# A change to a kernel

A Trainium2 kernel in Tile for eight cores. Each change is traced through the code before it is run; then its result is given, and at the end why.

## The inputs

From the reference program:

~~~python
kernel_name = 'mk_sandwich_d1_jaxref_r8_26acef'
~~~

The reference program's inputs, by name, type and shape, before any split over the cores:

~~~text
L0_attn_x: bfloat16 [4, 1024, 128]
L0_attn_Wq: bfloat16 [128, 128]
L0_attn_bq: bfloat16 [128]
L0_attn_Wk: bfloat16 [128, 128]
L0_attn_bk: bfloat16 [128]
L0_attn_Wv: bfloat16 [128, 128]
L0_attn_bv: bfloat16 [128]
L0_attn_Wo: bfloat16 [128, 128]
L0_attn_bo: bfloat16 [128]
L0_attn_rel_key: bfloat16 [256, 8]
L0_ffn_w1_w: bfloat16 [512, 128]
L0_ffn_w1_s: bfloat16 [512]
L0_ffn_w2_w: bfloat16 [512, 128]
L0_ffn_w2_s: bfloat16 [512]
L0_ffn_h1_w: bfloat16 [512, 512]
L0_ffn_h1_s: bfloat16 [512]
L0_ffn_h2_w: bfloat16 [512, 512]
L0_ffn_h2_s: bfloat16 [512]
L0_ffn_w3_w: bfloat16 [128, 512]
L0_ffn_w3_s: bfloat16 [128]
~~~

## The kernel

This version passes the check below. Lines that stand in the diff are not repeated here, as marked.

~~~python
# ... lines 1 to 3 stand in the diff
import concourse.tile as tile
# ... lines 5 to 339 stand in the diff
        ov = out[:, :, :].rearrange("b (k c h a) e -> b c a h k e", k=4, c=2, h=2, a=64)
        for b in range(4):
            for c in range(2):
                eng = nc.sync if c == 0 else nc.scalar
                for h in range(2):
                    eng.dma_start(
# ... lines 346 to 353 stand in the diff
~~~

## The check

Each version is built for the chip and then run in the instruction-level simulator with its race detector on. The run must end, and the outputs must be finite and agree with the reference within bounds. A version can fail by a data race, a semaphore race, a deadlock, NaN or inf, wrong values, a read of memory that it has not written, or a refusal by the build. The simulator fills memory that was never written with NaN and refuses most reads of bytes that still belong to an earlier tile. Tile gives a tile its slot at its first write; tiles of one tag take their slots in the order in which the code first writes them, while other ready work may be reordered; a deadlock over slots is found when the kernel is built.

## Change 1, to the kernel above

~~~diff
--- before.py
+++ after.py
@@ -1,3 +1,4 @@
+import contextlib
 import numpy as np
 import ml_dtypes
 import concourse.bass as bass
@@ -5,335 +6,422 @@
 from concourse import mybir
 from concourse.kernels.custom_comms.mesh import tile_mesh_allgather_device
 FP32 = mybir.dt.float32
+I32 = mybir.dt.int32
 BF16 = mybir.dt.bfloat16
 ACT = mybir.ActivationFunctionType
 ALU = mybir.AluOpType
 SCALE = 8 ** -0.5
 EPS = 1e-5
 TW = 440
+NEG = -1e30
+MAGIC = 0x5F3759DF
+C_ID = 0
+C_EDGE = 128
+C_HM = C_EDGE + 16
+C_DM = C_HM + 8
+C_CM = C_DM + 16
+C_I2 = C_CM + 192
+C_PM = C_I2 + 64
+C_RR = C_PM + 2
+C_W = C_RR + 1024
 def input_shard_spec():
     return {"L0_attn_x": (("core_a", "core_b"), None, None)}
 def _consts():
     p = np.arange(128)
-    ident = (p[:, None] == p[None, :])
-    causal = (p[:, None] <= p[None, :])
-    im = (7 - (p % 64) // 8)[:, None] == np.arange(8)[None, :]
+    q, d = p // 64, p % 8
+    ident = p[:, None] == p[None, :]
+    c = np.arange(128)[None, :]
+    rr = np.concatenate([(q[:, None] == c // 64) & (7 - i == (c % 64) // 8) & (c % 8 == d[:, None]) for i in range(8)], axis=1)
+    e, pp, i2 = p // 64, (p // 8) % 8, p % 8
+    cc = np.arange(8)[None, :]
+    lo = (e[:, None] == 0) & (pp[:, None] == np.maximum(cc - 8 + i2[:, None], 0))
+    hi = (e[:, None] == 1) & (pp[:, None] == cc + i2[:, None])
     hm = ((p // 8) % 8)[:, None] == np.arange(8)[None, :]
-    dm = (p % 8)[:, None] == np.arange(8)[None, :]
-    return np.concatenate([ident, causal, im, hm, dm], axis=1).astype(ml_dtypes.bfloat16)
+    dm = d[:, None] == (np.arange(16) % 8)[None, :]
+    a = p % 64
+    cm = np.where(np.arange(192)[None, :] - 64 > a[:, None], NEG, 0.0)
+    i2m = a[:, None] == np.arange(64)[None, :]
+    pm = ((p // 8) % 2)[:, None] == np.arange(2)[None, :]
+    parts = [ident, lo, hi, hm, dm, cm, i2m, pm, rr]
+    return np.concatenate([np.asarray(t, np.float32) for t in parts], axis=1).astype(ml_dtypes.bfloat16)
 def kernel(tc, ins, outs):
     nc = tc.nc
     x = ins["L0_attn_x"]
+    rel = ins["L0_attn_rel_key"]
     out = outs[0]
     cst = nc.inline_tensor(_consts(), name="cst")
-    pid = nc.partition_id()
-    r = pid % 2
-    import contextlib
     with contextlib.ExitStack() as st:
         cp = st.enter_context(tc.tile_pool(name="cp", bufs=1))
         wk = st.enter_context(tc.tile_pool(name="wk", bufs=4))
         lgp = st.enter_context(tc.tile_pool(name="lgp", bufs=3, space=bass.MemoryType.PSUM))
+        msp = st.enter_context(tc.tile_pool(name="msp", bufs=1, space=bass.MemoryType.PSUM))
         avp = st.enter_context(tc.tile_pool(name="avp", bufs=1, space=bass.MemoryType.PSUM))
-        msp = st.enter_context(tc.tile_pool(name="msp", bufs=1, space=bass.MemoryType.PSUM))
-        drp = st.enter_context(tc.tile_pool(name="drp", bufs=1, space=bass.MemoryType.DRAM))
         def ct(shape, dt, name):
             return cp.tile(shape, dt, name=name)
+        def lg_tile(name):
+            return lgp.tile([128, 2, 512], FP32, name=name, tag="lg")
+        msb = msp.tile([128, 2, 256], FP32, name="msb")
+        avb = avp.tile([128, 2, 8, 17], FP32, name="avb")
+        ms_next = [0]
+        def ms_tile(shape, dt, name):
+            half = msb[:, ms_next[0], :]
+            ms_next[0] = 1 - ms_next[0]
+            if dt == BF16:
+                half = half.bitcast(BF16)
+            n = int(np.prod(shape[1:]))
+            v = half[0:shape[0], 0:n]
+            return v.rearrange("p (a b) -> p a b", a=shape[1]) if len(shape) == 3 else v
         xt = ct([128, 8, 128], BF16, "xt")
         xv = x[0].rearrange("(n p) e -> p n e", p=128)
-        nc.sync.dma_start(out=xt[:, 0:4, :], in_=xv[:, 0:4, :])
-        zraw = ct([8, 256], BF16, "zraw")
-        rel = ins["L0_attn_rel_key"]
-        nc.scalar.dma_start(out=zraw[:], in_=rel[:, :].rearrange("p d -> d p"), allow_slow_non_contiguous=True)
-        C = ct([128, 280], BF16, "C")
-        nc.sync.dma_start(out=C[:], in_=cst[:, :])
-        W = {}
-        for nm in ("Wk", "Wq", "Wv"):
-            W[nm] = ct([128, 128], BF16, nm)
-            nc.sync.dma_start(out=W[nm][:], in_=ins["L0_attn_" + nm][:, :])
+        C = ct([128, C_RR], BF16, "C")
+        W = {nm: ct([128, 128], BF16, nm) for nm in ("Wk", "Wq", "Wv", "Wo")}
+        def ldw(eng, nm):
+            eng.dma_start(out=W[nm][:], in_=ins["L0_attn_" + nm][:, :])
+        T = ct([128, TW], BF16, "T")
+        nc.gpsimd.memset(T[:], 0.0)
+        nc.sync.dma_start(out=xt[:, 0:2, :], in_=xv[:, 0:2, :])
+        nc.scalar.dma_start(out=C[:], in_=cst[:, 0:C_RR])
+        ldw(nc.sync, "Wq")
+        ldw(nc.scalar, "Wk")
+        RR = ct([128, 8, 128], BF16, "RR")
+        nc.scalar.dma_start(out=RR[:].rearrange("p i c -> p (i c)"), in_=cst[:, C_RR:C_W])
+        cols = ct([128, 8], BF16, "cols")
+        def col(i, src, eng):
+            eng.dma_start(out=cols[:, i:i + 1], in_=src)
+            return cols[:, i:i + 1]
+        def vec(nm):
+            return ins[nm][:].rearrange("(p o) -> p o", o=1)
+        bqc = col(0, vec("L0_attn_bq"), nc.gpsimd)
+        bkc = col(1, vec("L0_attn_bk"), nc.gpsimd)
+        r0c = col(2, bass.AP(tensor=rel, offset=0, ap=[[0, 16], [1, 8], [1, 1]]), nc.gpsimd)
+        A = ct([128, 2, 2, 64], BF16, "A")
+        nc.sync.dma_start(out=xt[:, 2:4, :], in_=xv[:, 2:4, :])
+        nc.sync.dma_start(out=A[:, 0], in_=bass.AP(tensor=rel, offset=0, ap=[[8, 128], [0, 2], [1, 64]]))
+        nc.sync.dma_start(out=A[0:120, 1], in_=bass.AP(tensor=rel, offset=1024, ap=[[8, 120], [0, 2], [1, 64]]))
+        Eg = ct([128, 8], BF16, "Eg")
+        nc.gpsimd.dma_start(out=Eg[0:64, :], in_=bass.AP(tensor=rel, offset=0, ap=[[8, 8], [0, 8], [1, 8]]))
+        nc.gpsimd.dma_start(out=Eg[64:128, :], in_=bass.AP(tensor=rel, offset=1984, ap=[[8, 8], [0, 8], [1, 8]]))
+        ldw(nc.scalar, "Wv")
         nc.sync.dma_start(out=xt[:, 4:8, :], in_=xv[:, 4:8, :])
-        ident = C[:, 0:128]
-        imask = C[:, 256:264]
-        hmask = C[:, 264:272]
-        dmask = C[:, 272:280]
-        cm = ct([128, 64], BF16, "cm")
-        nc.scalar.dma_start(out=cm[:], in_=cst[:, bass.ds(r * 64 + 128, 64)])
-        def col(name, src):
-            t = ct([128, 1], BF16, name)
-            nc.gpsimd.dma_start(out=t[:], in_=src)
-            return t
-        bkc = col("bkc", ins["L0_attn_bk"][:].rearrange("(p o) -> p o", o=1))
-        bqc = col("bqc", ins["L0_attn_bq"][:].rearrange("(p o) -> p o", o=1))
-        r0c = ct([128, 1], BF16, "r0c")
-        nc.gpsimd.dma_start(out=r0c[:], in_=bass.AP(tensor=rel, offset=0, ap=[[0, 16], [1, 8], [1, 1]]))
-        bqB = ct([128, 128], BF16, "bqB")
-        nc.gpsimd.dma_start(out=bqB[:], in_=bass.AP(tensor=ins["L0_attn_bq"], offset=0, ap=[[0, 128], [1, 128]]))
-        bvc = col("bvc", ins["L0_attn_bv"][:].rearrange("(p o) -> p o", o=1))
-        bob = ct([128, 128], BF16, "bob")
-        nc.gpsimd.dma_start(out=bob[:], in_=bass.AP(tensor=ins["L0_attn_bo"], offset=0, ap=[[0, 128], [1, 128]]))
-        Wo = ct([128, 128], BF16, "Wo")
-        nc.sync.dma_start(out=Wo[:], in_=ins["L0_attn_Wo"][:, :])
-        WoP = ct([64, 2, 128], BF16, "WoP")
-        wov = ins["L0_attn_Wo"][:, :].rearrange("(c q d) e -> q c d e", c=8, q=2, d=8)
-        for q in range(2):
-            nc.sync.dma_start(out=WoP[:, q, :], in_=wov[q].rearrange("c d e -> (c d) e")) if False else [
-                nc.sync.dma_start(
-                    out=WoP[:, q, :],
-                    in_=bass.AP(tensor=ins["L0_attn_Wo"], offset=q * 8 * 128, ap=[[16 * 128, 8], [128, 8], [1, 128]]),
-                )
-            ]
+        ldw(nc.sync, "Wo")
+        pid = nc.partition_id()
+        r = pid % 2
+        ident = C[:, C_ID:C_ID + 128]
+        hmask = C[:, C_HM:C_HM + 8]
+        dmask = C[:, C_DM:C_DM + 16]
+        bvc = col(3, vec("L0_attn_bv"), nc.gpsimd)
+        s3c = col(4, vec("L0_ffn_w3_s"), nc.gpsimd)
+        bor = ct([1, 2, 128], BF16, "bor")
+        nc.gpsimd.dma_start(out=bor[:, 0, :], in_=ins["L0_attn_bo"][:].rearrange("(o e) -> o e", o=1))
         xo = ct([128, 4, 128], BF16, "xo")
         xov = x[0].rearrange("(k c h a) e -> c h a k e", k=4, c=2, h=2, a=64)
         for c in range(2):
-            nc.scalar.dma_start(out=xo[64 * c:64 * c + 64, :, :], in_=xov[c, bass.ds(r, 1)].rearrange("h a k e -> (h a) k e"))
-        w1n = ct([128, 4, 128], BF16, "w1n")
-        w2n = ct([128, 4, 128], BF16, "w2n")
-        h1n = ct([128, 4, 512], BF16, "h1n")
-        h2n = ct([128, 4, 512], BF16, "h2n")
+            nc.gpsimd.dma_start(out=xo[64 * c:64 * c + 64, :, :], in_=xov[c, bass.ds(r, 1)].rearrange("h a k e -> (h a) k e"))
+        wn = {}
+        sc = {}
+        for nm, wd in (("w1", 128), ("w2", 128), ("h1", 512), ("h2", 512)):
+            wn[nm] = ct([128, 4, wd], BF16, nm + "n")
+            nc.sync.dma_start(out=wn[nm][:], in_=ins["L0_ffn_" + nm + "_w"][:, :].rearrange("(p a) i -> p a i", a=4))
+            sc[nm] = ct([128, 4], BF16, nm + "s")
+            nc.gpsimd.dma_start(out=sc[nm][:], in_=ins["L0_ffn_" + nm + "_s"][:].rearrange("(p a) -> p a", a=4))
         w3n = ct([128, 512], BF16, "w3n")
-        for t, nm in ((w1n, "w1_w"), (w2n, "w2_w"), (h1n, "h1_w"), (h2n, "h2_w")):
-            nc.sync.dma_start(out=t[:], in_=ins["L0_ffn_" + nm][:, :].rearrange("(a p) i -> p a i", p=128))
         nc.sync.dma_start(out=w3n[:], in_=ins["L0_ffn_w3_w"][:, :])
-        scb = ct([128, 4, 4], BF16, "scb")
-        for i, nm in enumerate(("w1_s", "w2_s", "h1_s", "h2_s")):
-            nc.gpsimd.dma_start(
-                out=scb[:, i, :],
-                in_=ins["L0_ffn_" + nm][:].rearrange("(a p) -> p a", p=128),
-                allow_slow_non_contiguous=True,
-            )
-        s3c = col("s3c", ins["L0_ffn_w3_s"][:].rearrange("(p o) -> p o", o=1))
-        zpad = ct([8, 512], BF16, "zpad")
-        nc.gpsimd.memset(zpad[:], 0.0)
-        nc.vector.tensor_scalar(zpad[:, 129:385], zraw[:], zraw[:, 0:1], None, op0=ALU.subtract)
-        zd = drp.tile([8, 512], BF16, name="zd")
-        nc.scalar.dma_start(out=zd[:, :], in_=zpad[:])
-        T = ct([128, TW], BF16, "T")
-        for q in range(2):
-            src = src_dyn(nc, zd, r, q)
-            nc.sync.dma_start(out=T[64 * q:64 * q + 64, :], in_=src)
-        Vx = ct([128, 8, 16, 9], BF16, "Vx")
-        nc.gpsimd.memset(Vx[:], 1.0)
-        WqR = ct([128, 8, 128], BF16, "WqR")
-        for q in range(2):
-            nc.gpsimd.tensor_copy(
-                WqR[:, :, 64 * q:64 * q + 64].rearrange("p l (i d) -> p l i d", d=8),
-                W["Wq"][:, 64 * q:64 * q + 64].rearrange("p (l d) -> p l d", d=8).unsqueeze(2).to_broadcast([128, 8, 8, 8]),
-            )
+        Vx = ct([128, 8, 8, 17], BF16, "Vx")
+        hm5 = ct([128, 8, 64], BF16, "hm5")
+        nc.gpsimd.tensor_copy(hm5[:], hmask.unsqueeze(2).to_broadcast([128, 8, 64]))
+        nc.gpsimd.memset(Vx[:, :, :, 16:17], 1.0)
+        ones1 = ct([1, 128], BF16, "ones1")
+        nc.gpsimd.memset(ones1[:], 1.0)
         kb = ct([128, 1], FP32, "kb")
-        nc.vector.tensor_tensor(kb[:], bkc[:], r0c[:], ALU.add)
         bqf = ct([128, 1], FP32, "bqf")
-        nc.vector.tensor_copy(bqf[:], bqc[:])
-        bq_sel = ct([128, 8], FP32, "bq_sel")
-        bqt = ct([128, 8, 8], FP32, "bqt")
-        for q in range(2):
-            ps = slice(64 * q, 64 * q + 64)
-            nc.vector.tensor_tensor(
-                bqt[ps], bqB[ps, 64 * q:64 * q + 64].rearrange("p (l d) -> p l d", d=8),
-                dmask[ps].unsqueeze(1).to_broadcast([64, 8, 8]), ALU.mult,
-            )
-        nc.vector.tensor_reduce(bq_sel[:], bqt[:], axis=mybir.AxisListType.X, op=ALU.add)
-        stt = ct([128, 8, 6], FP32, "stt")
-        mv = ct([128, 8, 2], FP32, "mv")
-        lnv = ct([128, 8], FP32, "lnv")
-        rstd = ct([128, 8], FP32, "rstd")
-        xn = ct([128, 8, 128], BF16, "xn")
+        cmA = ct([128, 128], BF16, "cmA")
+        def rsqrt(v, w, name):
+            ve = wk.tile([128, w], FP32, name=name + "ve", tag="nve%d" % w)
+            hv = wk.tile([128, w], FP32, name=name + "hv", tag="nhv%d" % w)
+            y = wk.tile([128, w], FP32, name=name + "y", tag="ny%d" % w)
+            t = wk.tile([128, w], FP32, name=name + "t", tag="nt%d" % w)
+            V = nc.vector
+            V.tensor_scalar(ve[:], v, EPS, None, op0=ALU.add)
+            V.tensor_scalar(hv[:], ve[:], -0.5, None, op0=ALU.mult)
+            V.tensor_scalar(t[:].bitcast(I32), ve[:].bitcast(I32), 1, None, op0=ALU.logical_shift_right)
+            V.tensor_scalar(y[:].bitcast(I32), t[:].bitcast(I32), -1, MAGIC, op0=ALU.mult, op1=ALU.add)
+            for _ in range(2):
+                if w == 1:
+                    V.scalar_tensor_tensor(t[:], y[:], hv[:, 0:1], y[:], op0=ALU.mult, op1=ALU.mult)
+                else:
+                    V.tensor_tensor(t[:], y[:], y[:], ALU.mult)
+                    V.tensor_tensor(t[:], t[:], hv[:], ALU.mult)
+                V.scalar_tensor_tensor(y[:], t[:], 1.5, y[:], op0=ALU.add, op1=ALU.mult)
+            return y
         xnT = ct([128, 1024], BF16, "xnT")
-        xqT = ct([128, 512], BF16, "xqT")
         KT = ct([128, 1024], BF16, "KT")
-        qs = ct([128, 512], BF16, "qs")
+        qs = ct([128, 8, 64], BF16, "qs")
         Qb = ct([128, 8, 8, 64], BF16, "Qb")
         Qr = ct([128, 8, 8, 8, 8], BF16, "Qr")
-        epsb = ct([128, 1], FP32, "epsb")
-        nc.gpsimd.memset(epsb[:], EPS)
-        def rsqrt(o, v, tmp):
-            nc.scalar.activation(tmp, v, ACT.Ln, bias=epsb[:])
-            nc.scalar.activation(o, tmp, ACT.Exp, scale=-0.5)
-        for hf in range(2):
-            n0 = 4 * hf
-            for n in range(n0, n0 + 4):
-                nc.vector.bn_stats(stt[:, n, :], xt[:, n, :])
-                nc.vector.bn_aggr(mv[:, n, :], stt[:, n, :])
-            rsqrt(rstd[:, n0:n0 + 4], mv[:, n0:n0 + 4, 1], lnv[:, n0:n0 + 4])
-            tp = msp.tile([128, 4, 128], BF16, name="tp", tag="ms")
-            for n in range(n0, n0 + 4):
-                nc.vector.tensor_scalar(xn[:, n, :], xt[:, n, :], mv[:, n, 0:1], rstd[:, n:n + 1], op0=ALU.subtract, op1=ALU.mult)
-                nc.tensor.transpose(tp[:, n - n0, :], xn[:, n, :], ident)
-            cs = slice(512 * hf, 512 * hf + 512)
-            qsl = slice(256 * hf, 256 * hf + 256)
+        EL = ct([128, 16, 8], BF16, "EL")
+        def startup(G):
+            n0 = 2 * G
+            s6 = wk.tile([128, 2, 6], FP32, name="s6g", tag="s6g")
+            mv = wk.tile([128, 2, 2], FP32, name="mvg", tag="mvg")
+            for j in range(2):
+                nc.vector.bn_stats(s6[:, j, :], xt[:, n0 + j, :])
+                nc.vector.bn_aggr(mv[:, j, :], s6[:, j, :])
+            rs = rsqrt(mv[:, :, 1], 2, "g%d" % G)
+            xn = wk.tile([128, 2, 128], BF16, name="xn", tag="xn")
+            tp = ms_tile([128, 2, 128], BF16, "tp")
+            for j in range(2):
+                nc.vector.tensor_scalar(xn[:, j, :], xt[:, n0 + j, :], mv[:, j, 0:1], rs[:, j:j + 1], op0=ALU.subtract, op1=ALU.mult)
+                nc.tensor.transpose(tp[:, j, :], xn[:, j, :], ident)
+            cs = slice(256 * G, 256 * G + 256)
             nc.vector.tensor_copy(xnT[:, cs], tp[:].rearrange("p n t -> p (n t)"))
-            nc.vector.tensor_copy(
-                xqT[:, qsl].rearrange("p (m a) -> p m a", a=64),
-                xnT[:, cs].rearrange("p (m t) -> p m t", t=128)[:, :, bass.ds(r * 64, 64)],
+            pp = lg_tile("pp")
+            nc.tensor.matmul(pp[:, 0, 0:256], lhsT=W["Wq"][:], rhs=xnT[:, cs], start=True, stop=True)
+            nc.tensor.matmul(pp[:, 0, 256:512], lhsT=W["Wk"][:], rhs=xnT[:, cs], start=True, stop=True)
+            nc.vector.tensor_scalar(
+                qs[:, n0:n0 + 2, :],
+                pp[:, 0, 0:256].rearrange("p (m t) -> p m t", t=128)[:, :, bass.ds(r * 64, 64)],
+                bqf[:, 0:1], None, op0=ALU.add,
             )
-            kp = lgp.tile([128, 1024], FP32, name="kp", tag="lg")
-            nc.tensor.matmul(kp[:, 0:512], lhsT=W["Wk"][:], rhs=xnT[:, cs], start=True, stop=True)
-            nc.scalar.activation(KT[:, cs], kp[:, 0:512], ACT.Identity, bias=kb[:])
-            nc.tensor.matmul(kp[:, 512:768], lhsT=W["Wq"][:], rhs=xqT[:, qsl], start=True, stop=True)
-            nc.scalar.activation(qs[:, qsl], kp[:, 512:768], ACT.Identity, bias=bqf[:])
-            for hl in range(8):
-                nc.vector.tensor_scalar(
-                    Qb[:, n0:n0 + 4, hl, :], qs[:, qsl].rearrange("p (m a) -> p m a", a=64), hmask[:, hl:hl + 1], None, op0=ALU.mult
+            for j in range(2):
+                nc.tensor.matmul(
+                    pp[:, 1, 128 * j:128 * j + 128], lhsT=xnT[:, 128 * (n0 + j):128 * (n0 + j) + 128], rhs=W["Wv"][:], start=True, stop=True
                 )
-            for h2 in range(2):
-                qp = lgp.tile([128, 4, 256], FP32, name="qp", tag="lg")
-                for h4 in range(4):
-                    hl = 4 * h2 + h4
-                    nc.tensor.matmul(qp[:, h4, :], lhsT=WqR[:, hl, :], rhs=xqT[:, qsl], start=True, stop=True)
-                for h4 in range(4):
-                    hl = 4 * h2 + h4
-                    nc.vector.scalar_tensor_tensor(
-                        Qr[:, n0:n0 + 4, :, hl, :].rearrange("p m g i -> p (m g) i"),
-                        qp[:, h4, :].rearrange("p (g i) -> p g i", i=8),
-                        bq_sel[:, hl:hl + 1],
-                        imask.unsqueeze(1).to_broadcast([128, 32, 8]),
-                        op0=ALU.add, op1=ALU.mult,
+            vsrc = pp[:, 1, 0:256].rearrange("p (n c d) -> p n c d", n=2, d=16)
+            if G < 2:
+                nc.scalar.activation(KT[:, cs], pp[:, 0, 256:512], ACT.Identity, bias=kb[:])
+                nc.scalar.activation(Vx[:, n0:n0 + 2, :, 0:16], vsrc, ACT.Copy)
+            else:
+                nc.vector.tensor_scalar(KT[:, cs], pp[:, 0, 256:512], kb[:, 0:1], None, op0=ALU.add)
+                nc.vector.tensor_copy(Vx[:, n0:n0 + 2, :, 0:16], vsrc)
+            qp = lg_tile("qp")
+            for j in range(2):
+                m = n0 + j
+                nc.vector.tensor_tensor(Qb[:, m], qs[:, m, :].unsqueeze(1).to_broadcast([128, 8, 64]), hm5[:], ALU.mult)
+                for i1 in range(8):
+                    nc.tensor.matmul(
+                        qp[:, j, :].rearrange("p (g l i) -> p g l i", g=8, l=8)[:, :, :, i1],
+                        lhsT=RR[:, i1, :],
+                        rhs=Qb[:, m].rearrange("p l (g i) -> p g l i", i=8)[:, :, :, i1],
+                        start=True, stop=True,
                     )
-            vp = lgp.tile([128, 4, 128], FP32, name="vp", tag="lg")
-            for n in range(n0, n0 + 4):
-                nc.tensor.matmul(vp[:, n - n0, :], lhsT=xnT[:, 128 * n:128 * n + 128], rhs=W["Wv"][:], start=True, stop=True)
-            nc.scalar.activation(
-                Vx[:, n0:n0 + 4, :, 0:8], vp[:].rearrange("p n (h d) -> p n h d", d=8), ACT.Identity
+                dst = Qr[:, m].rearrange("p g l i -> p (g l i)")
+                if G < 2 and j == 1:
+                    nc.scalar.activation(dst, qp[:, j, :], ACT.Copy)
+                else:
+                    nc.vector.tensor_copy(dst, qp[:, j, :])
+        def rel_table():
+            nc.vector.tensor_tensor(
+                EL[:], Eg[:].unsqueeze(1).to_broadcast([128, 16, 8]), dmask.unsqueeze(2).to_broadcast([128, 16, 8]), ALU.mult
             )
-        bvr = ct([128, 128], BF16, "bvr")
-        nc.gpsimd.tensor_copy(bvr[:], bvc[:].to_broadcast([128, 128]))
-        boB = ct([128, 128], FP32, "boB")
-        bp = msp.tile([128, 128], FP32, name="bp", tag="ms")
-        nc.tensor.matmul(bp[:], lhsT=bvr[:], rhs=Wo[:], start=True, stop=True)
-        nc.vector.tensor_tensor(boB[:], bp[:], bob[:], ALU.add)
+            tps = lg_tile("tps")[:, 0, 0:264]
+            el = EL[:].rearrange("p i d -> p (i d)")
+            nc.tensor.matmul(tps[:, 0:8], lhsT=el, rhs=C[:, C_EDGE:C_EDGE + 8], start=True, stop=True)
+            nc.tensor.matmul(tps[:, 256:264], lhsT=el, rhs=C[:, C_EDGE + 8:C_EDGE + 16], start=True, stop=True)
+            nc.tensor.matmul(
+                tps[:, 8:136], lhsT=A[:, 0].rearrange("p q f -> p (q f)"), rhs=ident, start=True, stop=True
+            )
+            nc.tensor.matmul(
+                tps[:, 136:256], lhsT=A[0:120, 1].rearrange("p q f -> p (q f)"), rhs=ident[0:120, 0:120], start=True, stop=True
+            )
+            nc.vector.tensor_scalar(T[:, bass.ds(56 + r * 64, 264)], tps, r0c, None, op0=ALU.subtract)
+        rec = ct([128, 8, 8], FP32, "rec")
+        oT = ct([128, 2, 4, 128], BF16, "oT")
+        u = ct([128, 4, 128], FP32, "u")
+        mr = ct([128, 4], FP32, "mr")
+        xn2T = ct([128, 512], BF16, "xn2T")
+        WoM = ct([128, 2, 128], BF16, "WoM")
+        def pair(m, n, av):
+            dm = m - n
+            lg = lg_tile("lg")
+            for q in range(2):
+                ps = slice(64 * q, 64 * q + 64)
+                nc.tensor.matmul(
+                    lg[:, q, :], lhsT=KT[ps, 128 * n:128 * n + 128],
+                    rhs=Qb[ps, m, :, :].rearrange("p l a -> p (l a)"),
+                    start=True, stop=dm > 2, skip_group_check=True,
+                )
+            if dm == 0:
+                for q in range(2):
+                    ps = slice(64 * q, 64 * q + 64)
+                    nc.tensor.matmul(
+                        lg[:, q, :].rearrange("p (l a) -> p l a", a=64), lhsT=cmA[ps, :],
+                        rhs=C[ps, C_I2:C_I2 + 64].unsqueeze(1).to_broadcast([64, 8, 64]),
+                        start=False, stop=False, skip_group_check=True,
+                    )
+            if dm <= 2:
+                for g in range(8):
+                    t0 = -128 * dm - 8 * g + 312
+                    for q in range(2):
+                        ps = slice(64 * q, 64 * q + 64)
+                        nc.tensor.matmul(
+                            lg[:, q, :].rearrange("p (l a) -> p l a", a=64)[:, :, 8 * g:8 * g + 8],
+                            lhsT=T[ps, t0:t0 + 128],
+                            rhs=Qr[ps, m, g, :, :].rearrange("p l i -> p (l i)"),
+                            start=False, stop=g == 7, skip_group_check=True,
+                        )
+            P = wk.tile([128, 16, 64], BF16, name="P", tag="P")
+            nc.scalar.activation(P[:].rearrange("p h a -> p (h a)"), lg[:].rearrange("p q c -> p (q c)"), ACT.Exp, scale=SCALE)
+            for c in range(8):
+                nc.tensor.matmul(
+                    av[:, c, :], lhsT=P[:, 2 * c:2 * c + 2, :].rearrange("p h a -> p (h a)"),
+                    rhs=Vx[:, n, c, :],
+                    start=(n == 0 and c == 0), stop=(n == m), skip_group_check=True,
+                )
+        def attend(m):
+            av = avb[:, m % 2]
+            for n in range(m + 1):
+                pair(m, n, av)
+            oS = wk.tile([128, 8, 16], BF16, name="oS", tag="oS")
+            nc.vector.reciprocal(rec[:, m, :], av[:, :, 16])
+            nc.vector.tensor_tensor(oS[:], av[:, :, 0:16], rec[:, m, :].unsqueeze(2).to_broadcast([128, 8, 16]), ALU.mult)
+            otp = ms_tile([128, 128], BF16, "otp")
+            nc.tensor.transpose(otp[:], oS[:].rearrange("p c d -> p (c d)"), ident)
+            k, mm = m // 2, m % 2
+            nc.vector.tensor_copy(oT[:, :, k, 64 * mm:64 * mm + 64], otp[:].rearrange("p (q a) -> p q a", a=64))
+        def block_tail(k):
+            ao = ms_tile([128, 128], FP32, "ao")
+            for i in range(2):
+                nc.tensor.matmul(ao[:], lhsT=oT[:, i, k, :], rhs=WoM[:, i, :], start=i == 0, stop=False)
+            for i in range(2):
+                nc.tensor.matmul(ao[:], lhsT=ones1[:], rhs=bor[:, i, :], start=False, stop=i == 1)
+            s6 = wk.tile([128, 6], FP32, name="s6", tag="s6")
+            m2 = wk.tile([128, 2], FP32, name="m2", tag="m2")
+            nc.vector.bn_stats(s6[:], ao[:])
+            nc.vector.bn_aggr(m2[:], s6[:])
+            rs = rsqrt(m2[:, 1:2], 1, "o%d" % k)
+            nc.vector.scalar_tensor_tensor(u[:, k, :], ao[:], rs[:, 0:1], xo[:, k, :], op0=ALU.mult, op1=ALU.add)
+            nc.vector.tensor_tensor(mr[:, k:k + 1], m2[:, 0:1], rs[:], ALU.mult)
+            s6b = wk.tile([128, 6], FP32, name="s6b", tag="s6")
+            m2b = wk.tile([128, 2], FP32, name="m2b", tag="m2")
+            nc.vector.bn_stats(s6b[:], u[:, k, :])
+            nc.vector.bn_aggr(m2b[:], s6b[:])
+            rsb = rsqrt(m2b[:, 1:2], 1, "p%d" % k)
+            xn2 = wk.tile([128, 128], BF16, name="xn2", tag="xn2")
+            nc.vector.tensor_scalar(xn2[:], u[:, k, :], m2b[:, 0:1], rsb[:, 0:1], op0=ALU.subtract, op1=ALU.mult)
+            xtp = ms_tile([128, 128], BF16, "xtp")
+            nc.tensor.transpose(xtp[:], xn2[:], ident)
+            nc.vector.tensor_copy(xn2T[:, 128 * k:128 * k + 128], xtp[:])
         scf = ct([128, 4, 4], FP32, "scf")
-        nc.gpsimd.tensor_copy(scf[:], scb[:])
-        s1h = ct([128, 4], FP32, "s1h")
-        nc.vector.tensor_scalar(s1h[:], scf[:, 0, :], 0.5, None, op0=ALU.mult)
-        s12 = ct([128, 4], FP32, "s12")
-        nc.vector.tensor_tensor(s12[:], s1h[:], scf[:, 1, :], ALU.mult)
-        nc.gpsimd.tensor_scalar(w3n[:], w3n[:], s3c[:, 0:1], None, op0=ALU.mult)
-        w1T = ct([128, 512], BF16, "w1T")
-        w2T = ct([128, 512], BF16, "w2T")
-        h1T = ct([128, 4, 512], BF16, "h1T")
-        h2T = ct([128, 4, 512], BF16, "h2T")
+        s3f = ct([128, 1], FP32, "s3f")
+        wT = {
+            "w1": ct([128, 512], BF16, "w1T"), "w2": ct([128, 512], BF16, "w2T"),
+            "h1": ct([128, 4, 512], BF16, "h1T"), "h2": ct([128, 4, 512], BF16, "h2T"),
+        }
         w3T = ct([128, 4, 128], BF16, "w3T")
+        def scale_weights():
+            for i, nm in enumerate(("w1", "w2", "h1", "h2")):
+                if nm == "w2":
+                    nc.gpsimd.tensor_scalar(scf[:, i, :], sc[nm][:], 0.5, None, op0=ALU.mult)
+                else:
+                    nc.gpsimd.tensor_copy(scf[:, i, :], sc[nm][:])
+                for a in range(4):
+                    nc.gpsimd.tensor_scalar(wn[nm][:, a, :], wn[nm][:, a, :], scf[:, i, a:a + 1], None, op0=ALU.mult)
+            nc.gpsimd.tensor_copy(s3f[:], s3c)
+            nc.gpsimd.tensor_scalar(w3n[:], w3n[:], s3f[:, 0:1], None, op0=ALU.mult)
         def wtrans(dst, srcs):
-            tp = msp.tile([128, 4, 128], BF16, name="wtp", tag="ms")
+            tp = ms_tile([128, 4, 128], BF16, "wtp")
             for i, s in enumerate(srcs):
                 nc.tensor.transpose(tp[:, i, :], s, ident)
             nc.vector.tensor_copy(dst, tp[:].rearrange("p a b -> p (a b)"))
-        jobs = []
-        jobs.append((w1T[:], [w1n[:, a, :] for a in range(4)]))
-        jobs.append((w2T[:], [w2n[:, a, :] for a in range(4)]))
-        for kbk in range(4):
-            jobs.append((h1T[:, kbk, :], [h1n[:, a, 128 * kbk:128 * kbk + 128] for a in range(4)]))
-        for kbk in range(4):
-            jobs.append((h2T[:, kbk, :], [h2n[:, a, 128 * kbk:128 * kbk + 128] for a in range(4)]))
-        jobs.append((w3T[:].rearrange("p a b -> p (a b)"), [w3n[:, 128 * a:128 * a + 128] for a in range(4)]))
-        rec = ct([128, 8, 8], FP32, "rec")
-        oT = ct([64, 4, 2, 128], BF16, "oT")
-        x1 = ct([128, 4, 128], FP32, "x1")
-        xn2T = ct([128, 512], BF16, "xn2T")
-        for m in range(8):
-            av = avp.tile([128, 8, 18], FP32, name="av", tag="av")
-            for n in range(m + 1):
-                dm = m - n
-                lg = lgp.tile([128, 2, 512], FP32, name="lg", tag="lg")
-                for q in range(2):
-                    ps = slice(64 * q, 64 * q + 64)
-                    nc.tensor.matmul(
-                        lg[:, q, :], lhsT=KT[ps, 128 * n:128 * n + 128],
-                        rhs=Qb[ps, m, :, :].rearrange("p l a -> p (l a)"),
-                        start=True, stop=dm > 2, skip_group_check=True,
-                    )
-                if dm <= 2:
-                    for g in range(8):
-                        t0 = -128 * dm - 8 * g + 312
-                        for q in range(2):
-                            ps = slice(64 * q, 64 * q + 64)
-                            nc.tensor.matmul(
-                                lg[:, q, :].rearrange("p (l a) -> p l a", a=64)[:, :, 8 * g:8 * g + 8],
-                                lhsT=T[ps, t0:t0 + 128],
-                                rhs=Qr[ps, m, g, :, :].rearrange("p l i -> p (l i)"),
-                                start=False, stop=g == 7, skip_group_check=True,
-                            )
-                P = wk.tile([128, 16, 64], BF16, name="P", tag="P")
-                nc.scalar.activation(P[:].rearrange("p h a -> p (h a)"), lg[:].rearrange("p q c -> p (q c)"), ACT.Exp, scale=SCALE)
-                if dm == 0:
-                    nc.vector.tensor_tensor(P[:], P[:], cm[:].unsqueeze(1).to_broadcast([128, 16, 64]), ALU.mult)
-                for c in range(8):
-                    nc.tensor.matmul(
-                        av[:, c, :], lhsT=P[:, 2 * c:2 * c + 2, :].rearrange("p h a -> p (h a)"),
-                        rhs=Vx[:, n, 2 * c:2 * c + 2, :].rearrange("p h d -> p (h d)"),
-                        start=(n == 0 and c == 0), stop=(n == m), skip_group_check=True,
-                    )
-            oS = wk.tile([128, 8, 8], BF16, name="oS", tag="oS")
-            for q in range(2):
-                ps = slice(64 * q, 64 * q + 64)
-                nc.vector.reciprocal(rec[ps, m, :], av[ps, :, 9 * q + 8])
-                nc.vector.tensor_tensor(
-                    oS[ps, :, :], av[ps, :, 9 * q:9 * q + 8], rec[ps, m, :].unsqueeze(2).to_broadcast([64, 8, 8]), ALU.mult
-                )
-            otp = msp.tile([64, 128], BF16, name="otp", tag="ms")
-            nc.tensor.transpose(otp[:], oS[:].rearrange("p c d -> p (c d)"), ident)
-            k, mm = m // 2, m % 2
-            nc.vector.tensor_copy(oT[:, k, :, 64 * mm:64 * mm + 64], otp[:].rearrange("p (q a) -> p q a", a=64))
-            for _ in range(2):
-                if jobs:
-                    wtrans(*jobs.pop(0))
-            if mm == 1:
-                ao = msp.tile([128, 128], FP32, name="ao", tag="ms")
-                for q in range(2):
-                    nc.tensor.matmul(ao[:], lhsT=oT[:, k, q, :], rhs=WoP[:, q, :], start=q == 0, stop=q == 1)
-                t = wk.tile([128, 128], FP32, name="t", tag="t")
-                nc.vector.tensor_tensor(t[:], ao[:], boB[:], ALU.add)
-                s6 = wk.tile([128, 6], FP32, name="s6", tag="s6")
-                m2 = wk.tile([128, 2], FP32, name="m2", tag="m2")
-                rs = wk.tile([128, 2], FP32, name="rs", tag="rs")
-                nc.vector.bn_stats(s6[:], t[:])
-                nc.vector.bn_aggr(m2[:], s6[:])
-                rsqrt(rs[:, 0:1], m2[:, 1:2], rs[:, 1:2])
-                nc.vector.tensor_scalar(t[:], t[:], m2[:, 0:1], rs[:, 0:1], op0=ALU.subtract, op1=ALU.mult)
-                nc.vector.tensor_tensor(x1[:, k, :], t[:], xo[:, k, :], ALU.add)
-                s6b = wk.tile([128, 6], FP32, name="s6b", tag="s6")
-                m2b = wk.tile([128, 2], FP32, name="m2b", tag="m2")
-                rsb = wk.tile([128, 2], FP32, name="rsb", tag="rs")
-                nc.vector.bn_stats(s6b[:], x1[:, k, :])
-                nc.vector.bn_aggr(m2b[:], s6b[:])
-                rsqrt(rsb[:, 0:1], m2b[:, 1:2], rsb[:, 1:2])
-                xn2 = wk.tile([128, 128], BF16, name="xn2", tag="xn2")
-                nc.vector.tensor_scalar(xn2[:], x1[:, k, :], m2b[:, 0:1], rsb[:, 0:1], op0=ALU.subtract, op1=ALU.mult)
-                xtp = msp.tile([128, 128], BF16, name="xtp", tag="ms")
-                nc.tensor.transpose(xtp[:], xn2[:], ident)
-                nc.vector.tensor_copy(xn2T[:, 128 * k:128 * k + 128], xtp[:])
-        while jobs:
-            wtrans(*jobs.pop(0))
+        jobs = [(wT[nm][:], [wn[nm][:, a, :] for a in range(4)]) for nm in ("w1", "w2")]
+        for nm in ("h1", "h2"):
+            for b in range(4):
+                jobs.append((wT[nm][:, b, :], [wn[nm][:, a, b::4] for a in range(4)]))
+        jobs.append((w3T[:].rearrange("p a b -> p (a b)"), [w3n[:, b::4] for b in range(4)]))
         hA = ct([128, 4, 512], BF16, "hA")
         hB = ct([128, 4, 512], BF16, "hB")
         hC = ct([128, 4, 512], BF16, "hC")
-        for ob in range(4):
-            ab = lgp.tile([128, 2, 512], FP32, name="ab", tag="lg")
-            nc.tensor.matmul(ab[:, 0, :], lhsT=w1T[:, 128 * ob:128 * ob + 128], rhs=xn2T[:], start=True, stop=True)
-            nc.tensor.matmul(ab[:, 1, :], lhsT=w2T[:, 128 * ob:128 * ob + 128], rhs=xn2T[:], start=True, stop=True)
-            th = wk.tile([128, 512], FP32, name="th", tag="th")
-            nc.scalar.activation(th[:], ab[:, 0, :], ACT.Tanh, scale=s1h[:, ob:ob + 1])
-            nc.vector.scalar_tensor_tensor(th[:], th[:], 1.0, ab[:, 0, :], op0=ALU.add, op1=ALU.mult)
-            nc.vector.scalar_tensor_tensor(hA[:, ob, :], ab[:, 1, :], s12[:, ob:ob + 1], th[:], op0=ALU.mult, op1=ALU.mult)
-        for (wT, src, dst, si) in ((h1T, hA, hB, 2), (h2T, hB, hC, 3)):
-            for ob in range(4):
-                hp = lgp.tile([128, 512], FP32, name="hp", tag="lg")
-                for kbk in range(4):
-                    nc.tensor.matmul(hp[:], lhsT=wT[:, kbk, 128 * ob:128 * ob + 128], rhs=src[:, kbk, :], start=kbk == 0, stop=kbk == 3)
-                nc.scalar.activation(dst[:, ob, :], hp[:], ACT.Gelu, scale=scf[:, si, ob:ob + 1])
         mine = ct([128, 4, 128], BF16, "mine")
+        def silu(t0, t1):
+            w = t1 - t0
+            nb = 512 // w
+            for o0 in range(0, 4, nb):
+                obs = range(o0, min(4, o0 + nb))
+                ab = lg_tile("ab")
+                for i, nm in enumerate(("w1", "w2")):
+                    for j, ob in enumerate(obs):
+                        nc.tensor.matmul(
+                            ab[:, i, j * w:j * w + w], lhsT=wT[nm][:, 128 * ob:128 * ob + 128], rhs=xn2T[:, t0:t1], start=True, stop=True
+                        )
+                cw = w * len(obs)
+                th = wk.tile([128, 512], FP32, name="th", tag="th")
+                nc.scalar.activation(th[:, 0:cw], ab[:, 0, 0:cw], ACT.Tanh, scale=0.5)
+                nc.vector.scalar_tensor_tensor(th[:, 0:cw], th[:, 0:cw], 1.0, ab[:, 0, 0:cw], op0=ALU.add, op1=ALU.mult)
+                nc.vector.tensor_tensor(
+                    hA[:, o0:o0 + len(obs), t0:t1],
+                    th[:, 0:cw].rearrange("p (o t) -> p o t", t=w), ab[:, 1, 0:cw].rearrange("p (o t) -> p o t", t=w), ALU.mult,
+                )
+        def hidden(nm, src, dst, t0, t1):
+            w = t1 - t0
+            for o0 in range(0, 4, 2):
+                hp = lg_tile("hp")
+                for j in range(2):
+                    ob = o0 + j
+                    for b in range(4):
+                        nc.tensor.matmul(
+                            hp[:, j, 0:w], lhsT=wT[nm][:, b, 128 * ob:128 * ob + 128], rhs=src[:, b, t0:t1], start=b == 0, stop=b == 3
+                        )
+                nc.scalar.activation(dst[:, o0:o0 + 2, t0:t1], hp[:, :, 0:w], ACT.Gelu)
+        def final(k0, k1):
+            nk = k1 - k0
+            fp = ms_tile([128, 2, 128], FP32, "fp")
+            s6 = wk.tile([128, 2, 6], FP32, name="s6c", tag="s6g")
+            m2 = wk.tile([128, 2, 2], FP32, name="m2c", tag="mvg")
+            for j in range(nk):
+                k = k0 + j
+                for b in range(4):
+                    nc.tensor.matmul(fp[:, j, :], lhsT=hC[:, b, 128 * k:128 * k + 128], rhs=w3T[:, b, :], start=b == 0, stop=b == 3)
+                nc.vector.bn_stats(s6[:, j, :], fp[:, j, :])
+                nc.vector.bn_aggr(m2[:, j, :], s6[:, j, :])
+            rs = rsqrt(m2[:, 0:nk, 1], nk, "f%d" % k0)
+            mm = wk.tile([128, 2], FP32, name="mm", tag="mm")
+            nc.vector.tensor_tensor(mm[:, 0:nk], m2[:, 0:nk, 0], rs[:, 0:nk], ALU.mult)
+            nc.vector.tensor_tensor(mm[:, 0:nk], mm[:, 0:nk], mr[:, k0:k1], ALU.add)
+            for j in range(nk):
+                k = k0 + j
+                t = wk.tile([128, 128], FP32, name="tf", tag="tf")
+                nc.vector.scalar_tensor_tensor(t[:], fp[:, j, :], rs[:, j:j + 1], u[:, k, :], op0=ALU.mult, op1=ALU.add)
+                nc.vector.tensor_scalar(mine[:, k, :], t[:], mm[:, j:j + 1], None, op0=ALU.subtract)
+        nc.vector.tensor_copy(bqf[:], bqc)
+        startup(0)
+        nc.vector.tensor_tensor(kb[:], bkc, r0c, ALU.add)
+        rel_table()
+        nc.vector.tensor_copy(cmA[:], C[:, bass.ds(C_CM + 64 - r * 64, 128)])
+        startup(1)
+        attend(0)
+        attend(1)
+        for i in range(2):
+            nc.gpsimd.tensor_scalar(WoM[:, i, :], W["Wo"][:], C[:, C_PM + i:C_PM + i + 1], None, op0=ALU.mult)
+        bw = ms_tile([1, 128], FP32, "bw")
+        nc.tensor.matmul(bw[:], lhsT=bvc, rhs=W["Wo"][:], start=True, stop=True)
+        nc.vector.tensor_copy(bor[:, 1, :], bw[:])
+        scale_weights()
+        startup(2)
+        block_tail(0)
+        attend(2)
+        attend(3)
+        startup(3)
+        block_tail(1)
+        for m in (4, 5):
+            attend(m)
+            for _ in range(3):
+                wtrans(*jobs.pop(0))
+        silu(0, 256)
+        block_tail(2)
+        attend(6)
+        while jobs:
+            wtrans(*jobs.pop(0))
+        silu(256, 384)
+        attend(7)
+        hidden("h1", hA, hB, 0, 384)
+        block_tail(3)
+        silu(384, 512)
+        hidden("h2", hB, hC, 0, 384)
+        hidden("h1", hA, hB, 384, 512)
+        final(0, 2)
+        hidden("h2", hB, hC, 384, 512)
+        final(2, 4)
         every = ct([128, 8, 512], BF16, "every")
-        for k in range(4):
-            fp = msp.tile([128, 128], FP32, name="fp", tag="ms")
-            for kbk in range(4):
-                nc.tensor.matmul(fp[:], lhsT=hC[:, kbk, 128 * k:128 * k + 128], rhs=w3T[:, kbk, :], start=kbk == 0, stop=kbk == 3)
-            s6 = wk.tile([128, 6], FP32, name="s6c", tag="s6")
-            m2 = wk.tile([128, 2], FP32, name="m2c", tag="m2")
-            rs = wk.tile([128, 2], FP32, name="rsc", tag="rs")
-            nc.vector.bn_stats(s6[:], fp[:])
-            nc.vector.bn_aggr(m2[:], s6[:])
-            rsqrt(rs[:, 0:1], m2[:, 1:2], rs[:, 1:2])
-            t = wk.tile([128, 128], FP32, name="tf", tag="t")
-            nc.vector.tensor_scalar(t[:], fp[:], m2[:, 0:1], rs[:, 0:1], op0=ALU.subtract, op1=ALU.mult)
-            nc.vector.tensor_tensor(mine[:, k, :], t[:], x1[:, k, :], ALU.add)
         tile_mesh_allgather_device(
             tc, every[:], mine[:].rearrange("p k e -> p (k e)"), "R p f -> S p R f", replica_groups=[list(range(8))]
         )
@@ -346,8 +434,3 @@
                         out=ov[b, c, :, h],
                         in_=every[64 * c:64 * c + 64, 2 * b + h, :].rearrange("p (k e) -> p k e", e=128),
                     )
-def src_dyn(nc, zd, r, q):
-    base = zd[:, :]
-    win = base[:, bass.ds(65 - r * 64, TW)]
-    ap = [list(d) for d in win.ap]
-    return bass.AP(tensor=win.tensor, offset=win.offset, ap=[[1, 8], ap[0], ap[1]])
~~~

### Trace

1. The diff, hunk by hunk.
   - Imports and `_consts`: new column map `C_ID`..`C_W`; tables `lo`, `hi`, `cm`, `pm` and `rr`.
   - Pools: `lgp` 3 x [128,2,512] FP32, one `msb` [128,2,256], one `avb` [128,2,8,17].
   - Loads: `cols`, `A`, `Eg`, `RR`, `bor`, `wn`, `sc`; the DRAM tile `zd` and `src_dyn` go.
   - `rsqrt`: an integer seed and Newton steps on VectorE replace Ln/Exp.
   - `startup(G)`: four groups of two token blocks, writing `xnT`, `qs`, `KT`, `Vx`, `Qb`, `Qr`.
   - `rel_table`: builds `T` by matmuls into `tps`.
   - `pair`/`attend`/`block_tail`: additive mask, 17-column `av`, `WoM`, `u` and `mr`.
   - FFN: `scale_weights`, `silu`, `hidden`, `final`.
   - Driver: a new order of calls at the end; the gather is unchanged.

2. PSUM space. A `lg` slot is 2·512·4 = 4096 bytes, two banks; three slots make six. `msb` is 2·256·4 = 2048 bytes, one bank. `avb` is 2·8·17·4 = 1088 bytes, padded to one bank. The total is eight banks, which is all there are. It fits.

3. Do the `ms_tile` views stay in their halves? Half is 1024 bytes. `wtp` is 4·128 bf16 = 1024; `fp` is 2·128 FP32 = 1024; `otp` is 256; `ao` is 512. All fit. Both halves share a bank, and the Trainium skill's PSUM page says a first matmul clears the bits of the whole bank in the written quadrants. `ao` is the four-matmul group; in code order its four matmuls are adjacent, with no other `ms_tile` between them. An interleave would need TensorE work moved between them, which the printed lines do not show.

4. `av` bits. `start=(n == 0 and c == 0)` clears the bank once per m; c=1..7 then find clear bits and overwrite, and n=1.. add. For m=1 the clear also reaches half 0, whose group has ended at n=m=0. The data of half 0 stays, since only bits are cleared. In code order this holds up to m=7.

5. Is the new `T` the same table? The old one held rel row j = i'+t-64-64r, less row 0. The new write starts at t = 56+64r, so j = s+i'-8. For s=0..7, `lo` picks row max(s-8+i',0). For s=8, `A[:,0]` at partition 0 gives row i', which equals j. For s=136, `A[0:120,1]` starts at offset 1024/8 = row 128, and j = 128+i'. For s=256, `hi` gives 248+i'. Where j passes 255 the value is -r0 or zero, at p > a+64r, which the mask covers. Its last row read by `A` is 128+119+7 = 254, in bounds. The partitions 120..127 of `A[:,1]` are never read. Columns outside the window are zero from `nc.gpsimd.memset(T[:], 0.0)`; `t0` spans 0 to 312, so the last column is 439 < 440.

6. `Qr`. `RR[:, i1]` sends row (q,l,d) to columns with i' = 7-i1 and the same d and q. `Qb` is masked to l = hl, so the sum over l keeps one term. This reproduces the old `imask` product. All 128 output partitions and all 512 columns (8 trips of 64) are written before the evacuation.

7. `rsqrt`. The shift is a bit operation on I32, alone in its instruction. `-1, MAGIC` runs in fp32, so it loses tens of units of about 1.6e9, small beside the seed's own error. Two Newton steps with `hv = -0.5 ve` give (1.5 - 0.5 v y²) y. `EPS` keeps `ve` positive. Finite and close enough.

8. Attention output. `oS` holds both heads' 16 columns, and only those with e = q are valid; `WoM[:, i]` zeroes the rows with (p//8)%2 != i, so `ao` keeps the valid ones. `bor[:,0]` is bo and `bor[:,1]` is bv·Wo, both written before `block_tail(0)`. Leaving the mean out of `u` shifts each token by a constant, which the second norm ignores, and `final` subtracts `mr`. This closes as equal algebra.

9. Now the writers of the small tiles, name by name, in the driver's order. The opening lines are:
   `nc.vector.tensor_copy(bqf[:], bqc)`
   `startup(0)`
   `nc.vector.tensor_tensor(kb[:], bkc, r0c, ALU.add)`
   `rel_table()`
   `bqf` is written before `startup(0)`. `hm5`, `RR`, `C`, `xt[:, 0:2]`, `Wq`, `Wk` and `Wv` are loaded or built above. Which of the operands of `startup(0)` is left?

10. With G=0 the branch `if G < 2` issues `nc.scalar.activation(KT[:, cs], pp[:, 0, 256:512], ACT.Identity, bias=kb[:])`. The bias operand reads all 128 FP32 words of `kb`. Does any line write `kb` earlier? `kb = ct([128, 1], FP32, "kb")` only declares it; no memset and no DMA names it. The removed hunk held `nc.vector.tensor_tensor(kb[:], bkc[:], r0c[:], ALU.add)` directly after the declaration, ahead of all use; the new one comes after the call of `startup(0)`.

11. Could the scheduler put the add first? Dependencies are recorded as instructions are issued, so the read in `startup(0)` comes first and the add is a later write that must wait for it. No edge makes the read wait for the add, and the order is thus fixed wrongly on every schedule. `cp` has `bufs=1` and `kb` its own name, so no earlier tile supplies these bytes. `startup(1)` and the later groups do follow the add. Only columns 0..255 of `KT` take the bad bias, but every `attend(m)` reads n=0.

12. Remaining driver checks. `cmA` is written before `attend(0)`; `T` and `EL` before it too; `scale_weights` precedes every `wtrans`; `xn2T` 0..255 is written by `block_tail(0)` and `block_tail(1)` before `silu(0, 256)`; `hA` 384..511 before `hidden("h1", hA, hB, 384, 512)`; `every` and `mine` as before. These are in order.

13. Weighing. The layout, the table and the algebra hold. The read of `kb` ahead of its only write is certain on every schedule. It is met in the first startup group as a read of a never-written tile. If it were let through, NaN in `KT` would follow, but the unwritten read itself comes first. The forecast is a failure by that read.

Verdict before the run: it reads memory that it has not written, or goes out of bounds (chance of passing: 4 in 100).

### Result

The version read memory that it had not written, or went out of bounds.

~~~text
concourse.bass_interp.WorkerFailure: Worker process crashed during simulation: 1 (exit code 1), 2 (exit code 1), 3 (exit code 1), 4 (exit code 1), 5 (exit code 1), 6 (exit code 1), 7 (exit code 1), 8 (exit code 1)
Worker 1 raised RuntimeError: Attempt to read data for sbuf tensor kb_177 (id: 31) accessed memory that's uninitialized
(The other workers' errors are in this exception's `raised`, and on stderr.)
~~~

## Trying a fix

Steps 10 and 11 found this fault. The message's `kb_177` is the tile declared by `kb = ct([128, 1], FP32, "kb")`, uninitialized at the bias read of `startup(0)`; the eight workers run the same code. The add has to precede that call, where `bqf` is already written.

~~~diff
--- before.py
+++ after.py
@@ -384,6 +384,6 @@
                 nc.vector.tensor_scalar(mine[:, k, :], t[:], mm[:, j:j + 1], None, op0=ALU.subtract)
         nc.vector.tensor_copy(bqf[:], bqc)
+        nc.vector.tensor_tensor(kb[:], bkc, r0c, ALU.add)
         startup(0)
-        nc.vector.tensor_tensor(kb[:], bkc, r0c, ALU.add)
         rel_table()
         nc.vector.tensor_copy(cmA[:], C[:, bass.ds(C_CM + 64 - r * 64, 128)])
~~~

With the add issued first, the bias read of `startup(0)` depends on it, and its operands `bkc` and `r0c` are loaded above. No tile, slot or byte is added, and both instructions run anyway. What remains is a fault that the early stop hid: an accumulation in the shared bank of `msb`, the new edges of `T`, or the accuracy of `rsqrt`. Steps 2 to 8 and 12 found none, so a pass is likely. Chance of passing: 85 in 100.

The patched version passed the check.

The run confirms that the reordered opening passes the whole check; the patched version was not run on a chip. The patch cures the fault by moving one printed line. It keeps the rest of the driver's order and gives up only the add's place behind `startup(0)`, so in code order the add now precedes that group's VectorE work. The opening lines show no other tile read before its write.

## Why change 1 failed

The deciding rule is that Tile orders accesses as the code issues them, so a write issued after a read waits for that read and cannot feed it. It comes from how Tile tracks dependencies. Before the change the add stood directly after the declaration, ahead of the projection loop, and that place protected the bias reads.

A chip could be harmed too (not run): the activation would add whatever bytes SBUF held to `KT` columns 0 to 255, while columns 256 to 1023 get the proper bias. `attend(0)` and `attend(1)` read only the first 256 columns, so there a finite wrong bias shifts all keys of a query alike within a head. The softmax cancels that shift up to rounding, as long as the exponentials stay in range; `pair` subtracts no maximum, so a large bias could still make them overflow or vanish. From m=2 on, `attend(m)` reads both kinds of column, so the error is not one shift common to all keys.

The trace in hindsight. The forecast before the first run was right. Step 10 decided it by asking which line writes the bias tile before its read, and step 11 closed the escape through reordering. Step 3 is incomplete: it names `ao` as the group that accumulates over four matmuls, while `fp` in `final` also accumulates four matmuls for each j, and those are adjacent in code order too. Steps 3 and 4 argued PSUM bank sharing from code order alone; the patched version keeps those lines and passed in the simulator, which settles nothing about the chip. The table, seed and output algebra of steps 5 to 8 also stand in the patched version and met the check's bounds there. No second fault showed.

To carry over. When a change wraps setup code in functions and reorders their calls, list each small tile that a function reads from outside and find its first write in issue order before the first call, taking the branch for that call's argument.
